# A change to a kernel

A Trainium2 kernel in raw Bass. Each change is traced through the code before it is run; then its result is given, and at the end why.

## The kernel

This version passes the check below. Parts that the changes do not touch are left out, as marked.

~~~python
from contextlib import ExitStack
import numpy as np
import concourse.bass as bass
from concourse import mybir
F32 = mybir.dt.float32
BF16 = mybir.dt.bfloat16
I32 = mybir.dt.int32
ALU = mybir.AluOpType
ACT = mybir.ActivationFunctionType
AX = mybir.AxisListType
P = 128
B, S, D = 4, 1024, 128
H, DH = 16, 8
NT = S // P
NTILES = B * NT
HALF = 512
FF = 512
FC = FF // P
QUADS = H // 4
ROWS = 64
VW = 32
# ... lines 22 to 25 left out
Q_PARTS, K_PARTS = {"hi": 0, "mid": 1, "lo": 2}, {"hi": 2, "mid": 1, "lo": 0}
PAIRED = ((0, slice(0, 3 * DH), slice(0, 3 * DH)), (3 * DH, slice(0, 2 * DH), slice(DH, 3 * DH)),
          (5 * DH, slice(0, DH), slice(2 * DH, 3 * DH)))
NE = 8
# ... lines 30 to 32 left out
SLOTS = SLOT_TILES * P
ALL_SLOTS = NE * SLOTS
NO_SLOT = ALL_SLOTS
ROW = D + 2
BUFS = 3
# ... lines 38 to 40 left out
def linker(engine, semaphore, base):
    count = [0]
# ... lines 43 to 48 left out
class Space:
    def __init__(self, nc):
        self.nc, self.stack = nc, ExitStack()
    def __enter__(self):
        self.stack.__enter__()
        return self
    def __exit__(self, *e):
        return self.stack.__exit__(*e)
    def sb(self, name, shape, dt=F32):
        return self.stack.enter_context(self.nc.sbuf_tensor(name, shape, dt))
    def psum(self, name):
        return self.stack.enter_context(self.nc.psum_tensor(name, [P, 8, HALF], F32))
    def sem(self, name):
        return self.stack.enter_context(self.nc.semaphore(name))
class Groups:
    def __init__(self, m):
        self.q, self.k = m.sb("q_groups", [P, QUADS, 2, S], BF16), m.sb("k_groups", [P, QUADS, 2, S], BF16)
        self.zeroed = m.sem("groups_zeroed")
        self.loaded = [m.sem(f"groups_loaded{s}") for s in range(QUADS)]
        self.masks = [m.sb(n, [P, 2, P], BF16) for n in ("chooseB", "hideB", "hide_laterB")]
        self.masks_loaded = m.sem("masks_loaded")
    def load_masks(self, sp, A):
        for t, name in zip(self.masks, ("choose", "hide", "hide_later")):
            sp.dma_start(t[:], A[name]).then_inc(self.masks_loaded, 16)
    def clear(self, engine, t):
        engine.memset(t[:, :, :, :].rearrange("p s a f -> p (s a f)").bitcast(F32), 0.0).then_inc(self.zeroed, 1)
    def load_first(self, sp, A, b, s):
        for half in range(2):
# ... lines 77 to 80 left out
        for half in range(2):
# ... lines 82 to 86 left out
class SecondLayer:
    def __init__(self, m, kept_until):
        self.w_out, self.w_proj, self.w_vg = m.sb("w_outC", [P, D]), m.sb("w_projC", [P, 4, P]), m.sb("w_vgC", [P, 2, P])
        self.w_router, self.b_router = m.sb("w_routerC", [P, NE]), m.sb("b_routerC", [P, NE])
        self.ident, self.same_head = m.sb("identC", [P, P]), m.sb("same_headC", [P, P])
        self.tables = m.sb("tablesC", [P, 4, S])
        self.eps, self.power, self.warm = m.sb("epsC", [P, NT]), m.sb("powC", [P, NT]), m.sb("warmC", [P, NT])
# ... lines 94 to 100 stand in the diff
        self.x1, self.xn = m.sb("x1C", [P, NT, D]), m.sb("xnC", [P, NT, D])
        names = ("const init den_loaded rden_ready rden_stored in_loaded heads_loaded gated head_ready s_done x1_half x1_ready stats "
                 "moments var_ready rstd_ready xn_ready turned xnT_ready").split()
        self.sems = {"x1_stored": kept_until.x1_stored, **{n: m.sem(n + "C") for n in names}}
    def consts(self):
        return [(self.w_out, "w_outT"), (self.w_proj, "w_proj1"), (self.w_router, "w_routerT"), (self.w_vg, "w_vg1"),
                (self.tables, "tables1"), (self.same_head, "same_head")]
    def load_u(self, sp, A, b):
        sp.dma_start(self.u[:, :, :], A["u"][b + 1].rearrange("(t p) c -> p t c", p=P)).then_inc(self.sems["in_loaded"], 16)
    def load_x(self, sp, A, b):
        sp.dma_start(self.x[:, :, :], A["x"][b].rearrange("(t p) c -> p t c", p=P)).then_inc(self.sems["in_loaded"], 16)
    def load_heads(self, sp, A, b):
# ... lines 113 to 118 stand in the diff
        self.heads_stored, self.slots_cleared = [m.sem(f"out_storedB{c}") for c in range(2)], m.sem("slots_clearedB")
        self.second_stored, self.x1_stored = [m.sem(f"storedC{i}") for i in range(2)], m.sem("x1_storedC")
        self.inside_stored, self.diag_stored = ([m.sem(f"{n}_storedD{i}") for i in range(2)] for n in ("out", "diag"))
        self.sums_stored = [m.sem(f"sums_storedD{s}") for s in range(QUADS)]
    def wait_rows(self, engine):
        for i in range(2):
            engine.wait_ge(self.rows_stored[i], 16 * 15 * (B // 2))
# ... lines 126 to 137 stand in the diff
        for i in range(2):
            engine.wait_ge(self.inside_stored[i], 64 * B * QUADS // 2)
            engine.wait_ge(self.diag_stored[i], 16 * 2 * B * QUADS)
class TokenOrder:
    def __init__(self, m):
        self.causal, self.before, self.rank = m.sb("causalD", [P, P]), m.sb("beforeR", [P, P], BF16), m.sb("rankR", [P, NE])
        self.loaded = m.sem("constR")
# ... lines 145 to 147 left out
class ExpertBuffers:
    def __init__(self, m):
        self.ident = m.sb("identE", [P, P])
        self.x = m.sb("xE", [P, BUFS, SLOT_TILES, ROW])
        self.fc1, self.fc2 = m.sb("fc1E", [P, BUFS, FF]), m.sb("fc2E", [P, BUFS, FC, D])
        self.b1, self.b2, self.ls = m.sb("b1E", [P, BUFS, FC]), m.sb("b2E", [P, BUFS, D]), m.sb("lsE", [P, BUFS, D])
        self.x_in, self.w_in = ([m.sem(f"{n}E{i}") for i in range(BUFS)] for n in ("x_in", "w_in"))
    def load_ident(self, sp, A):
        sp.dma_start(self.ident[:, :], A["ident"]).then_inc(self.x_in[0], 16)
    def load_x(self, sp, A, e):
        sp.dma_start(self.x[:, e % BUFS], A["slot_x"][e * SLOTS:(e + 1) * SLOTS, :].rearrange("(t p) c -> p t c", p=P)
                     ).then_inc(self.x_in[e % BUFS], 16)
    def load_weights(self, sp, A, e):
        i = e % BUFS
        for dst, src in ((self.fc1[:, i, :], A["fc1T"][e]), (self.b1[:, i, :], A["fc1_b"][e]), (self.fc2[:, i], A["fc2T"][e]),
                         (self.b2[:, i, :], A["fc2_b"][e:e + 1].broadcast_to((P, D))),
                         (self.ls[:, i, :], A["ls"][e:e + 1].broadcast_to((P, D)))):
            sp.dma_start(dst, src).then_inc(self.w_in[i], 16)
# ... lines 166 to 173 left out
def project_and_ffn(nc, A, groups, kept_until):
    LOW, HIGH = slice(0, P // 2), slice(P // 2, P)
    with Space(nc) as m:
# ... lines 177 to 186 left out
        stat, mom, held = m.sb("statA", [P, NT, 6]), m.sb("momA", [P, NT, 2]), m.sb("heldA", [P, 1])
# ... lines 188 to 190 left out
        roped, rest = m.sb("ropedA", [P, 2, S]), m.sb("restA", [P, 2, S])
# ... lines 192 to 195 left out
        hi, mid, lo = (m.sb(n, [P, 2, 2, S], BF16) for n in ("hiA", "midA", "loA"))
        vaug = m.sb("vaugA", [P, 2, NT, H, VW])
        u = m.sb("uA", [P, 2, NT, D])
        loaded, ready = m.sem("constA"), m.sem("initA")
        x_loaded, stats, moments = m.sem("x_loadedA"), m.sem("statsA"), m.sem("momentsA")
# ... lines 201 to 205 left out
        hi_ready, rest_ready = m.sem("hi_readyA"), m.sem("rest_readyA")
        mid_ready, lo_ready = m.sem("mid_readyA"), m.sem("lo_readyA")
        h_done, gelu_done, u_done, u_ready = (m.sem(n) for n in ("h_doneA", "gelu_doneA", "u_doneA", "u_readyA"))
        stored, aug_stored = kept_until.rows_stored, m.sem("aug_storedA")
# ... lines 210 to 212 left out
        halves = [slice(half * HALF, half * HALF + HALF) for half in range(2)]
# ... lines 214 to 219 left out
                def store_parts(b, name, part):
                    for j, (layer, rows) in enumerate((("q0", Q_ROWS), ("k0", K_ROWS))):
                        for r in rows[name]:
                            sp.dma_start(A[layer][b, DH * r:DH * r + DH].rearrange("r h s -> (r h) s"),
                                         part[:, b % 2, j, :]).then_inc(stored[b % 2], 16)
# ... lines 225 to 480 left out
def attention(nc, A, groups, second, kept_until):
    NQ = B * QUADS
# ... lines 483 to 497 left out
    AHEAD, DELAY = 16, 4
    RING, BANKS = 4, 3
    LAG, DEEP = 5, 16
    def stream(x):
        first = [(x + 2, g) for g in range(AHEAD)]
        after = [(x + 1, g) for g in range(AHEAD, UNITS)] + first[:DELAY] + [(x + 1, None)] + first[DELAY:]
        return [u for u in after if u[0] < NQ]
    prologue = [(0, g) for g in range(AHEAD)] + stream(-1)
    order = prologue + [u for x in range(NQ) for u in stream(x)]
# ... lines 507 to 512 left out
    with Space(nc) as m:
        ps = m.psum("psB")
        mxb = [ps[:, i, :] for i in range(RING)]
        st = [ps[:, RING + i, :] for i in range(BANKS)]
        pv = ps[:, 7, :]
        ident, g2 = second.ident, second.sems
        choose, hide, hide_later = groups.masks
        q, k, in_loaded = groups.q, groups.k, groups.loaded
        mx, mx2 = m.sb("mxB", [P, 2, 2, 2, NT]), m.sb("mx2B", [P, 2, 2, 2, NT // 2])
# ... lines 522 to 528 stand in the diff
        st_done, exp_done, pv_done = (m.sem(n) for n in ("st_doneB", "exp_doneB", "pv_doneB"))
        out_kept, out_stored = m.sem("out_keptB"), kept_until.heads_stored
# ... lines 531 to 534 left out
        halves = [slice(HALF * i, HALF * i + HALF) for i in range(2)]
        fours = [slice(4 * i, 4 * i + 4) for i in range(2)]
        half = [slice(ROWS * i, ROWS * i + ROWS) for i in range(2)]
        with nc.Block() as block:
            @block.sync
            def _(sp):
                def load(x):
# ... lines 542 to 544 left out
                    sp.dma_start(v[:, s, :, :], A["v0"][b].rearrange("p (t f) -> p t f", t=NT)[
                        :, :, s * 4 * VW:(s + 1) * 4 * VW]).then_inc(in_loaded[s], 16)
                def place(x):
                    for part in range(2):
# ... lines 549 to 559 stand in the diff
                    sp.dma_start(second.den[:, b, :], A["o0"][b, :, DH, :].rearrange("h (c i) -> h c i", i=P)
                                 ).then_inc(g2["den_loaded"], 16)
# ... lines 562 to 566 left out
                kept_until.wait_rows(sp)
# ... lines 568 to 572 left out
                for x in range(NQ):
# ... lines 574 to 585 left out
                    else:
# ... lines 587 to 593 left out
                        second.load_x(sp, A, 1)
# ... lines 595 to 601 stand in the diff
                        second.load_heads(sp, A, 0)
                    if x + QUADS < NQ:
                        sp.wait_ge(pv_done, SLOTS_B * (x + 1))
                        load(x + QUADS)
            @block.vector
            def _(dve):
                def reciprocals(b):
                    dve.wait_ge(g2["den_loaded"], 16 * (b + 1))
                    nc.vector.reciprocal(second.rden[:, b, :], second.den[:, b, :]).then_inc(g2["rden_ready"], 1)
                for n, (x, g) in enumerate(order):
                    if n == AHEAD:
                        nc.vector.memset(empty[:, :, 0:D + 1], 0.0).then_inc(emptied, 1)
                        nc.vector.memset(empty[:, :, D + 1], float(2 * N)).then_inc(emptied, 1)
                    par = x % 2
                    if (x, g) == (SCALED, None):
# ... lines 617 to 643 left out
                x1, gate, xn, stat, mom, rstd = second.x1, second.gate, second.xn, second.stat, second.mom, second.rstd
# ... lines 645 to 696 left out
            def _(act):
                def keep(x, c):
# ... lines 699 to 705 stand in the diff
                nc.scalar.activation(second.warm[:, :], second.eps[:, :], ACT.Exp)
                for x in range(NQ):
                    for e, (j, heads) in enumerate(steps):
                        n = UNITS * x + e
                        w = slot_width(j) * len(heads)
                        if n >= DEEP:
                            act.wait_ge(pv_done, read_up_to(n - DEEP))
                        act.wait_ge(st_done, n + 1)
                        nc.scalar.activation(probs[:, n % DEEP, 0:w], st[n % BANKS][:, 0:w], ACT.Exp,
                                             scale=DH ** -0.5).then_inc(exp_done, 1)
# ... lines 716 to 725 left out
            def _(pe):
# ... lines 727 to 733 left out
                def for_maximum(x, g):
# ... lines 735 to 743 left out
                    def score(i):
                        hq = heads[i]
# ... lines 746 to 757 left out
                def for_products(x, e):
# ... lines 759 to 767 left out
                    def score(i):
                        hq = heads[i]
# ... lines 770 to 832 left out
                for x in range(NQ):
                    todo = stream(x)
                    pe.wait_ge(neg_placed[x % 2], PLACED * (x // 2 + 1))
                    for e, (j, heads) in enumerate(steps):
# ... lines 837 to 846 left out
                        if x == NQ - 1 and e == PROJECT_AT:
                            output_projection()
                        if x == NQ - 1 and e == TURN_AT:
                            turn_rows()
# ... lines 851 to 857 stand in the diff
        w_router, b_router, same_head = second.w_router, second.b_router, second.same_head
# ... lines 859 to 869 stand in the diff
        names = ("shift_ready projected vg_done v_kept g_kept router_done logits_ready terms_ready roped_ready hi_ready rest_ready mid_ready "
                 "lo_ready k_roped k_turned k_kept sum_done state_ready inter_done inter_kept").split()
        g = {**second.sems, **{n: m.sem(n + "C") for n in names}}
        stored = kept_until.second_stored
        STORES = SECOND_STORES
        LOADS = 16 * 2
        halves = [slice(half * HALF, half * HALF + HALF) for half in range(2)]
# ... lines 877 to 879 left out
        with nc.Block() as block:
# ... lines 881 to 886 stand in the diff
                sp.dma_start(A["rden"][B - 1].rearrange("h (c i) -> h c i", i=P), rden[:, B - 1, :]).then_inc(g["rden_stored"], 16)
                order.load(sp, A)
                def pair(it, last):
                    x1_out = [[as_held(A[n][bass.ds(it * 2 + i + 1, 1)]) for n in ("x1", "xn1")]
# ... lines 891 to 895 left out
                    k_rows = [{n: split_rows(A["k1"], it * 2 + i, r) for n, r in K_PARTS.items()} for i in range(2)]
                    count = [{n: in_register(sp, turn(it, i)(per, extra)) for n, per, extra in (
                        ("v_kept", 2, 2), ("x1_ready", 2, 4), ("g_kept", 2, 2),
                        ("xn_ready", NT, 2 * NT), ("hi_ready", 2, 2), ("mid_ready", 2, 2), ("lo_ready", 2, 2),
# ... lines 900 to 906 stand in the diff
                        for s in range(GROUPS_AHEAD):
                            groups.load_second(sp, A, 0, s)
# ... lines 909 to 912 left out
                    for i in range(2):
# ... lines 914 to 916 left out
                        sp.wait_ge(g["v_kept"], count[i]["v_kept"])
                        sp.dma_start(vd[i], v[:, i]).then_inc(stored[i], 16)
                        if not last:
                            sp.wait_ge(g["x1_ready"], count[i]["x1_ready"])
                            second.load_u(sp, A, b + 2)
                            second.load_x(sp, A, b + 2)
                        if not last or i == 0:
                            sp.wait_ge(g["xn_ready"], count[i]["xn_ready"])
                            sp.dma_start(x1_out[i][0], x1[:, :, :]).then_inc(g["x1_stored"], 16)
                            sp.dma_start(x1_out[i][1], xn[:, :, :]).then_inc(g["x1_stored"], 16)
                        sp.wait_ge(g["g_kept"], count[i]["g_kept"])
                        sp.dma_start(gd[i], gate1[:, i]).then_inc(stored[i], 16)
                        sp.wait_ge(g["hi_ready"], count[i]["hi_ready"])
# ... lines 930 to 939 stand in the diff
                    pair(it, False)
                pair(B // 2 - 1, True)
            @block.vector
            def _(dve):
                nc.vector.memset(state[:, 0, :], 0.0).then_inc(g["init"], 1)
                for i in range(2):
                    dve.sem_inc(stored[i], 1)
                dve.sem_inc(g["x1_stored"], 1)
                dve.sem_inc(g["logits_ready"], 1)
                def heads(at):
                    dve.wait_ge(g["heads_loaded"], at(LOADS, LOADS))
                    for half, c in enumerate(halves):
                        nc.vector.tensor_tensor(headT[:, c], oT[:, c], scale[:, c], ALU.mult).then_inc(g["head_ready"], 1)
# ... lines 953 to 971 left out
                def pair(it, last):
# ... lines 973 to 1005 left out
            def _(pool):
# ... lines 1007 to 1018 left out
                def pair(it, last):
                    for i in range(2):
                        at = turn(it, i)
                        def rope(half):
# ... lines 1023 to 1025 left out
                            for j, ready in ((1, "k_roped"), (0, "roped_ready")):
                                nc.gpsimd.tensor_tensor(roped[:, j, halves[half]], terms[:, half, 2 * j, :],
                                                        terms[:, half, 2 * j + 1, :], ALU.add).then_inc(g[ready], 1)
                        rope(0)
                        if not last or i == 0:
                            deviation(turn(it, i + 1))
                        rope(1)
# ... lines 1033 to 1044 stand in the diff
                pair(B // 2 - 1, True)
# ... lines 1046 to 1052 stand in the diff
                    nc.scalar.copy(xnT[:, i, halves[half]], ps[:, half, :]).then_inc(g["xnT_ready"], 1)
                def pair(it, last):
                    for i in range(2):
# ... lines 1056 to 1065 stand in the diff
                            nc.scalar.activation(gate[:, :, :], u[:, :, :], ACT.Silu).then_inc(g["gated"], 1)
                        act.wait_ge(stored[i], it * (16 * STORES) + 1)
                        for half, t4 in enumerate(fours):
# ... lines 1069 to 1181 left out
def routing(nc, A, m, counts, L, order):
    TK = 2 * NTILES
    before, rank, loaded = order.before, order.rank, order.loaded
# ... lines 1185 to 1191 left out
    first = m.sb("firstR", [P, 2, NTILES])
# ... lines 1193 to 1202 left out
    weight = m.sb("weightR", [P, 2, NTILES])
# ... lines 1204 to 1218 left out
    def choose(dve, counts_read, counts_at):
# ... lines 1220 to 1250 left out
        for kk in range(2):
# ... lines 1252 to 1328 left out
        ready()
# ... lines 1330 to 1338 stand in the diff
    COUNT_AT = 2 * SLOTS_D
    FIRST_SCATTER, SCATTERS = 3, 6
    wide = [(hq, t) for t in (7, 6, 5) for hq in range(4)]
# ... lines 1342 to 1346 left out
        half = (i + 1) % 2
# ... lines 1348 to 1351 left out
    with Space(nc) as m:
# ... lines 1353 to 1356 left out
        causal, loaded = order.causal, order.loaded
        ones = m.sb("onesD", [P, VW])
        q, k, in_loaded = groups.q, groups.k, groups.loaded
# ... lines 1360 to 1367 stand in the diff
        score_filled, score_read = m.sem("score_filledD"), m.sem("score_readD")
# ... lines 1369 to 1375 stand in the diff
        IN_BEFORE, IN = 16 * 5 * B, 16 * 4 * len(PAIRED)
        def diag_before(group):
            return 4 * (group // 2) - (1 if group % 2 == 0 else 0)
# ... lines 1379 to 1382 left out
        with nc.Block() as block:
            @block.sync
            def _(sp):
                def load_values(b):
                    sp.dma_start(v[:, b % 2, :, 0:D], A["v1"][b].rearrange("p (t c) -> p t c", c=D)).then_inc(v_loaded[b % 2], 16)
# ... lines 1388 to 1400 stand in the diff
                            expert.load_weights(sp, A, e)
                    if n == BANKS - 6:
                        sp.wait_ge(scattered, 16 * 2 * NT * B)
                        for e in range(BUFS):
# ... lines 1405 to 1423 stand in the diff
                        sp.wait_ge(po_done, 2 * n)
                        load_values(n // (4 * QUADS) + 1)
            @block.vector
            def _(dve):
# ... lines 1428 to 1454 left out
                for g in range(NQ):
                    b, s = divmod(g, QUADS)
                    if b:
                        dve.wait_ge(sums_stored[s], 16 * b)
# ... lines 1459 to 1470 left out
            @block.gpsimd
# ... lines 1472 to 1487 stand in the diff
                    scatter(i)
                pool.wait_ge(scattered, 16 * 2 * NT * B)
            @block.scalar
            def _(act):
                def add_wide(n, s, hq, t):
                    act.wait_ge(score_filled, n + 1)
                    src, unit = score[n % SCORE_RING][:, 0:P * t], 4 * (t - 1) + hq
                    nc.scalar.activation(src, src, ACT.Abs, accum_out=sums[:, s, unit:unit + 1]).then_inc(score_read, 1)
                def keep_counts(n):
                    act.wait_ge(score_filled, n + 1)
                    nc.scalar.copy(counts[:, :, :].rearrange("p b f -> p (b f)"), score[n % SCORE_RING]).then_inc(score_read, 1)
# ... lines 1499 to 1505 left out
                def keep_bank(n):
                    group = n // 4
# ... lines 1508 to 1533 left out
            def _(pe):
# ... lines 1535 to 1548 left out
                def piece_parts(n):
                    half, pair, units = pieces[n % PIECES]
                    return len(units) if units else 4
                def piece_part(n, s, i):
                    half, pair, units = pieces[n % PIECES]
# ... lines 1554 to 1558 left out
                    else:
                        hq, t = units[i]
# ... lines 1561 to 1580 left out
                def diagonal_sums(n):
                    group, pair = divmod(n - 1, 2)
                    if pair == 0:
                        g, later = divmod(group, 2)
# ... lines 1585 to 1594 left out
                for beat in range(AHEAD + 3 * BANKS + 2):
                    g, j = divmod(beat, SLOTS_D)
                    b, s = divmod(g, QUADS)
                    if g < NQ:
# ... lines 1599 to 1604 left out
                        hq, t = wide[j]
# ... lines 1606 to 1618 left out
                    if beat >= AHEAD:
                        bank, step = divmod(beat - AHEAD, 3)
                        if step == 0 and bank < BANKS:
                            inside(2 * bank)
# ... lines 1623 to 1629 stand in the diff
    GELUS = 2 * FC
    with Space(nc) as m:
# ... lines 1632 to 1642 left out
        sums, diag = m.sb("sumsE", [P, 2, QUADS, U, 4]), m.sb("diagE", [P, 2, P])
        gate1 = m.sb("gate1E", [P, 2, NT, D])
        outT = m.sb("outTE", [P, S])
# ... lines 1646 to 1655 stand in the diff
        y_biased, y_scaled, shared_ready, z_ready = (m.sem(n) for n in ("y_biasedE", "y_scaledE", "shared_readyE", "z_readyE"))
# ... lines 1657 to 1662 left out
        moe_ready, silued, prod_ready, done, stored = (m.sem(n) for n in ("moe_readyE", "siluedE", "prod_readyE", "doneE", "storedE"))
        WEIGHTS, RETS, SENT, DEN_STEPS, RET_STEPS = 16 * 5, 16 * 5, 16 * SLOT_TILES, 4, 9
        with nc.Block() as block:
            @block.sync
            def _(sp):
# ... lines 1668 to 1674 left out
                def load_rows(b):
# ... lines 1676 to 1681 stand in the diff
                load_retention(1)
                for e in range(NE):
# ... lines 1684 to 1690 left out
                    if e == 4:
                        for b in range(B):
                            sp.dma_start(x1[:, b], A["x1"][b].rearrange("p (t c) -> p t c", c=D)).then_inc(x1_loaded, 16)
# ... lines 1694 to 1704 left out
            def _(pool):
                for e in range(NE):
                    for t in range(SLOT_TILES):
                        pool.wait_ge(z_ready, SLOT_TILES * e + t + 1)
                        pool.indirect_dma_start(A["back"], bass.IndirectOffsetOnAxis(ap=to[:, e % 2, t:t + 1], axis=0),
                                                z[:, e % 2, t, :], None, bounds_check=2 * N - 1,
                                                oob_is_err=False).then_inc(sent[e % 2], 16)
# ... lines 1712 to 1795 left out
            def _(dve):
# ... lines 1797 to 1880 left out
                def last_expert():
                    e = NE - 1
                    i, at, first = e % BUFS, e % 2, 2 * e
# ... lines 1884 to 1917 left out
                def result(b):
                    dve.wait_ge(gated_ready, b + 1)
                    for half, t4 in enumerate(fours):
                        dve.wait_ge(silued, 2 * b + half + 1)
                        V.tensor_tensor(rows[1][:, b, t4, :], gated[:, b, t4, :], gate[:, b % 2, t4, :], ALU.mult).then_inc(prod_ready, 1)
                    for half, t4 in enumerate(fours):
                        dve.wait_ge(prod_ready, 2 * b + half + 1)
                        V.tensor_tensor(res[:, b, t4, :], rows[1][:, b, t4, :], x1[:, b, t4, :], ALU.add).then_inc(done, 1)
# ... lines 1926 to 1931 left out
def program(nc, A):
# ... lines 1933 to 1945 stand in the diff
    i = np.arange(S, dtype=f)
    d = np.arange(DH)
    sign = np.where(d % 2 == 0, -1.0, 1.0)
    ang0 = np.minimum(i, 255)[:, None] * (10000.0 ** (-2.0 * (d // 2) / DH))[None, :]
    rows = lambda a: np.tile(a.T, (H, 1))
# ... lines 1951 to 1979 left out
def layouts(inp):
# ... lines 1981 to 1986 left out
    q1, k1, v1, g1 = (t["L1_attn_W" + n] for n in "qkvg")
# ... lines 1988 to 2011 left out
    A = {n: nc.dram_tensor(n, a.shape, mybir.dt.from_np(a.dtype), kind="ExternalInput").ap() for n, a in arrays.items()}
    for n, (shape, dt) in SCRATCH.items():
        A[n] = nc.dram_tensor(n, shape, dt).ap()
# ... lines 2015 to 2024 left out
~~~

## The check

Each version is built for the chip and then run in the instruction-level simulator with its race detector on. The run must end, and the outputs must be finite and agree with the reference within bounds. A version can fail by a data race, a semaphore race, a deadlock, NaN or inf, wrong values, a read of memory that it has not written, or a refusal by the build. The simulator fills memory that was never written with NaN and refuses most reads of bytes that still belong to an earlier tile.

## Change 1, to the kernel above

~~~diff
--- before.py
+++ after.py
@@ -94,7 +94,7 @@
         self.den, self.rden = m.sb("denC", [P, B, P]), m.sb("rdenC", [P, B, P])
         self.oT, self.scale = m.sb("oTC", [P, S]), m.sb("scaleC", [P, S])
         self.x, self.u, self.gate = m.sb("xC", [P, NT, D]), m.sb("uC", [P, NT, D]), m.sb("gateC", [P, NT, D])
-        self.headT = m.sb("headTC", [P, S])
+        self.headT, self.last_out = m.sb("headTC", [P, S]), m.sb("last_outC", [P, HALF])
         self.stat, self.mom, self.held = m.sb("statC", [P, NT, 6]), m.sb("momC", [P, NT, 2]), m.sb("heldC", [P, 1])
         self.var, self.rstd = m.sb("varC", [P, NT]), m.sb("rstdC", [P, NT])
         self.xnT = m.sb("xnTC", [P, 2, S])
@@ -113,6 +113,28 @@
         for dst, src in ((self.oT, A["o0"][b, :, 0:DH, :]), (self.scale, A["rden"][b][:, None, :].broadcast_to((H, DH, S)))):
             sp.dma_start(dst[:, :], src).then_inc(self.sems["heads_loaded"], 16)
 HEAD_STORES, SECOND_STORES = 16 * 4, 6 + 3
+def store_heads(sp, A, x, c, held, stored):
+    b, s = divmod(x, QUADS)
+    for hq in range(4):
+        sp.dma_start(A["o0"][b, 4 * s + hq, :, c * HALF:(c + 1) * HALF], held[VW * hq:VW * hq + 2 * DH, :]).then_inc(stored[c], 16)
+class LastParts:
+    def __init__(self, m):
+        self.held = m.sb("last_parts", [P, 2 * 2 * NT * ROW])
+        self.rest = self.held[:, 0:2 * S].rearrange("p (j s) -> p j s", j=2)
+        self.mid, self.lo = (self.held[:, i * S:i * S + S].bitcast(BF16).rearrange("p (j s) -> p j s", j=2) for i in (2, 3))
+        self.ready, self.stored = m.sem("last_lo_ready"), m.sem("last_parts_stored")
+    def rows(self):
+        return [self.held[:, i * 2 * NT * ROW:(i + 1) * 2 * NT * ROW].rearrange("p (k t c) -> p k t c", k=2, t=NT) for i in range(2)]
+    def results(self):
+        return self.held[:, 0:B * NT * D].rearrange("p (b t c) -> p b t c", b=B, t=NT)
+    def form_lo(self, nc):
+        for j in range(2):
+            ins = nc.gpsimd.tensor_tensor(self.lo[:, j, :], self.rest[:, j, :], self.mid[:, j, :], ALU.subtract)
+        ins.then_inc(self.ready, 1)
+    def store(self, sp, A, name, part):
+        for layer, parts in (("q1", Q_PARTS), ("k1", K_PARTS)):
+            r, j = DH * parts[name], 0 if layer == "q1" else 1
+            sp.dma_start(A[layer][B - 1, :, r:r + DH, :].rearrange("h d s -> (h d) s"), part[:, j, :]).then_inc(self.stored, 16)
 class KeptUntil:
     def __init__(self, m):
         self.rows_stored = [m.sem(f"storedA{i}") for i in range(2)]
@@ -126,12 +148,15 @@
     def wait_heads(self, engine):
         for c in range(2):
             engine.wait_ge(self.heads_stored[c], HEAD_STORES * B * QUADS)
+    def wait_heads_but_last(self, engine):
+        for c in range(2):
+            engine.wait_ge(self.heads_stored[c], HEAD_STORES * (B * QUADS - c))
     def wait_slots(self, engine):
         engine.wait_ge(self.slots_cleared, 16 * (NE + 2 * NTILES // 4))
     def wait_second(self, engine):
         engine.wait_ge(self.x1_stored, 32 * B + 1)
         for i in range(2):
-            engine.wait_ge(self.second_stored[i], 16 * SECOND_STORES * (B // 2) + 1)
+            engine.wait_ge(self.second_stored[i], 16 * (SECOND_STORES * (B // 2) - 4 * i) + 1)
     def wait_retention(self, engine):
         for s in range(QUADS):
             engine.wait_ge(self.sums_stored[s], 16 * B)
@@ -522,7 +547,7 @@
         neg = m.sb("negB", [64, 2, P], BF16)
         parts, top = m.sb("partsB", [P, 2, 2, 32]), m.sb("topB", [P, 2, 32], BF16)
         empty = m.sb("emptyB", [P, SLOT_TILES, ROW])
-        out = m.sb("outB", [P, 2, HALF])
+        out = [m.sb("outB", [P, HALF]), second.last_out]
         v = m.sb("vB", [P, QUADS, NT, 4 * VW])
         probs = m.sb("probsB", [P, DEEP, HALF])
         loaded, emptied, slots_cleared = m.sem("constB"), m.sem("emptiedB"), kept_until.slots_cleared
@@ -549,11 +574,8 @@
                         sp.dma_start(q[AUG + part:AUG + part + ROWS + 1:ROWS, x % QUADS, :, :],
                                      neg[32 * part:32 * part + 32, x % 2, :]).then_inc(neg_placed[x % 2], 16)
                 def store(x, c):
-                    b, s = divmod(x, QUADS)
                     sp.wait_ge(out_kept, 2 * x + c + 1)
-                    for hq in range(4):
-                        sp.dma_start(A["o0"][b, 4 * s + hq, :, c * HALF:(c + 1) * HALF],
-                                     out[VW * hq:VW * hq + 2 * DH, c, :]).then_inc(out_stored[c], 16)
+                    store_heads(sp, A, x, c, out[c], out_stored)
                 def load_dens(b):
                     for c in range(2):
                         sp.wait_ge(out_stored[c], STORED * QUADS * (b + 1))
@@ -595,7 +617,8 @@
                         sp.wait_ge(g2["xn_ready"], NT)
                         for name, held in (("x1", second.x1), ("xn1", second.xn)):
                             sp.dma_start(A[name][0].rearrange("p (t c) -> p t c", c=D), held[:, :, :]).then_inc(g2["x1_stored"], 16)
-                    store(x, 1)
+                    if x + 1 < NQ:
+                        store(x, 1)
                     if x == SCALED:
                         sp.wait_ge(g2["rden_stored"], 16)
                         second.load_x(sp, A, 0)
@@ -699,7 +722,7 @@
                     act.wait_ge(pv_done, SLOTS_B * x + (4 if c == 0 else SLOTS_B))
                     if x:
                         act.wait_ge(out_stored[c], STORED * x)
-                    nc.scalar.copy(out[:, c, :], pv).then_inc(out_kept, 1)
+                    nc.scalar.copy(out[c][:, :], pv).then_inc(out_kept, 1)
                 act.wait_ge(g2["in_loaded"], 16)
                 nc.scalar.activation(second.gate[:, :, :], second.u[:, :, :], ACT.Silu).then_inc(g2["gated"], 1)
                 act.wait_ge(g2["init"], 2)
@@ -851,7 +874,7 @@
                     assert not todo
                 for y in waiting:
                     products(*y)
-def between_layers(nc, A, groups, L, second, order, kept_until):
+def between_layers(nc, A, groups, L, second, order, kept_until, last_parts):
     with Space(nc) as m:
         ps = m.psum("psC")
         ident, tables, w_proj, w_vg, w_out = second.ident, second.tables, second.w_proj, second.w_vg, second.w_out
@@ -859,11 +882,12 @@
         eps, power, den, rden = second.eps, second.power, second.den, second.rden
         oT, scale, x, u, gate, headT, x1 = second.oT, second.scale, second.x, second.u, second.gate, second.headT, second.x1
         stat, mom, held, var, rstd, xn, xnT = (second.stat, second.mom, second.held, second.var, second.rstd, second.xn, second.xnT)
-        hi, mid, lo = (m.sb(n, [P, 2, 2, S], BF16) for n in ("hiC", "midC", "loC"))
+        hi = [m.sb(f"hiC{i}", [P, 2, S], BF16) for i in range(2)]
+        mid, lo = [m.sb("midC", [P, 2, S], BF16), last_parts.mid], [m.sb("loC", [P, 2, S], BF16), last_parts.lo]
         v, gate1 = m.sb("vC", [P, 2, NT, D]), m.sb("gate1C", [P, 2, NT, D])
         inter = m.sb("interC", [P, 2, S])
         terms = m.sb("termsC", [P, 2, 4, HALF])
-        roped, rest = m.sb("ropedC", [P, 2, S]), m.sb("restC", [P, 2, S])
+        roped, rest = m.sb("ropedC", [P, 2, S]), last_parts.rest
         k_tok = m.sb("k_tokC", [P, NT, P])
         state = m.sb("stateC", [P, NT, P])
         shift = m.sb("shiftC", [P, NT])
@@ -881,6 +905,7 @@
             @block.sync
             def _(sp):
                 as_held = lambda ap: ap.rearrange("a p (t c) -> p (a t) c", c=D)
+                store_heads(sp, A, B * QUADS - 1, 1, second.last_out, kept_until.heads_stored)
                 kept_until.wait_heads(sp)
                 sp.dma_start(den[:, B - 1, :], A["o0"][B - 1, :, DH, :].rearrange("h (c i) -> h c i", i=P)).then_inc(g["den_loaded"], 16)
                 sp.wait_ge(g["rden_ready"], B)
@@ -900,7 +925,7 @@
                         ("inter_kept", 2, 3))} for i in range(2)]
                     def store_parts(i, name, part):
                         for j, rows in ((0, q_rows[i]), (1, k_rows[i])):
-                            sp.dma_start(rows[name], part[:, i, j, :]).then_inc(stored[i], 16)
+                            sp.dma_start(rows[name], part[i][:, j, :]).then_inc(stored[i], 16)
                     if last:
                         sp.wait_ge(stored[0], 16 * STORES + 1)
                         sp.wait_ge(groups.zeroed, 4)
@@ -930,10 +955,11 @@
                         store_parts(i, "hi", hi)
                         if b + 3 < B:
                             load_heads(b + 3)
-                        sp.wait_ge(g["mid_ready"], count[i]["mid_ready"])
-                        store_parts(i, "mid", mid)
-                        sp.wait_ge(g["lo_ready"], count[i]["lo_ready"])
-                        store_parts(i, "lo", lo)
+                        if not last or i == 0:
+                            sp.wait_ge(g["mid_ready"], count[i]["mid_ready"])
+                            store_parts(i, "mid", mid)
+                            sp.wait_ge(g["lo_ready"], count[i]["lo_ready"])
+                            store_parts(i, "lo", lo)
                         sp.wait_ge(g["inter_kept"], count[i]["inter_kept"])
                         sp.dma_start(nd[i], inter[:, i, :]).then_inc(stored[i], 16)
                 for it in range(B // 2 - 1):
@@ -1033,12 +1059,12 @@
                         for half, c in enumerate(halves):
                             pool.wait_ge(g["hi_ready"], at(2, half + 1))
                             for j in range(2):
-                                ins = nc.gpsimd.tensor_tensor(rest[:, j, c], roped[:, j, c], hi[:, i, j, c], ALU.subtract)
+                                ins = nc.gpsimd.tensor_tensor(rest[:, j, c], roped[:, j, c], hi[i][:, j, c], ALU.subtract)
                             ins.then_inc(g["rest_ready"], 1)
-                        for half, c in enumerate(halves):
+                        for half, c in enumerate(halves if not last or i == 0 else ()):
                             pool.wait_ge(g["mid_ready"], at(2, half + 1))
                             for j in range(2):
-                                ins = nc.gpsimd.tensor_tensor(lo[:, i, j, c], rest[:, j, c], mid[:, i, j, c], ALU.subtract)
+                                ins = nc.gpsimd.tensor_tensor(lo[i][:, j, c], rest[:, j, c], mid[i][:, j, c], ALU.subtract)
                             ins.then_inc(g["lo_ready"], 1)
                 for it in range(B // 2 - 1):
                     pair(it, False)
@@ -1046,7 +1072,7 @@
             @block.scalar
             def _(act):
                 act.sem_inc(g["inter_kept"], 1)
-                kept_until.wait_heads(act)
+                kept_until.wait_heads_but_last(act)
                 kept_until.wait_slots(act)
                 def columns(at, i, half):
                     act.wait_ge(g["turned"], at(2, half + 1))
@@ -1056,10 +1082,10 @@
                         at, ahead = turn(it, i), turn(it, i + 1)
                         def first_part(half):
                             act.wait_ge(g["roped_ready"], at(2, half + 3))
-                            nc.scalar.copy(hi[:, i, :, halves[half]], roped[:, :, halves[half]]).then_inc(g["hi_ready"], 1)
+                            nc.scalar.copy(hi[i][:, :, halves[half]], roped[:, :, halves[half]]).then_inc(g["hi_ready"], 1)
                         def second_part(half):
                             act.wait_ge(g["rest_ready"], at(2, half + 1))
-                            nc.scalar.copy(mid[:, i, :, halves[half]], rest[:, :, halves[half]]).then_inc(g["mid_ready"], 1)
+                            nc.scalar.copy(mid[i][:, :, halves[half]], rest[:, :, halves[half]]).then_inc(g["mid_ready"], 1)
                         if not last or i == 0:
                             act.wait_ge(g["in_loaded"], ahead(LOADS, LOADS))
                             act.wait_ge(g["x1_half"], at(2, 2))
@@ -1330,9 +1356,28 @@
         V.tensor_tensor(flat2[3], flat2[2], keep[:, :], ALU.mult).then_inc(routed, 1)
         yield
     return exponentials, count_tokens, choose, index, weight, routed
-def retention(nc, A, groups, L, order, expert, kept_until):
+BANKS_KEPT = 8
+class LastBanks:
+    def __init__(self, m):
+        self.out, self.sums = m.sb("outD", [P, BANKS_KEPT, HALF]), m.sb("sumsD", [P, QUADS, 4 * (NT - 1)])
+    def store_inside(self, sp, A, g, stored):
+        b, s, first = g // QUADS, g % QUADS, 4 * (g % 2)
+        for hq in range(4):
+            sp.dma_start(A["o1"][b, 4 * s + hq].rearrange("r (j i) -> r j i", j=4),
+                         self.out[VW * hq:VW * hq + DH, first:first + 4, 0:2 * P]).then_inc(stored[g % 2], 16)
+    def store_diagonal(self, sp, A, n, stored):
+        group, pair = divmod(n - 1, 2)
+        b, s, c = group // (2 * QUADS), group // 2 % QUADS, group % 2
+        sp.dma_start(A["diag"][b, s, 4 * c:4 * c + 4, 2 * P * pair:2 * P * pair + 2 * P],
+                     self.out[0:P:VW, n % BANKS_KEPT, 2 * P:4 * P]).then_inc(stored[n // 4 % 2], 16)
+    def store_sums(self, sp, A, g, stored):
+        b, s = divmod(g, QUADS)
+        sp.dma_start(A["sums"][b, s], self.sums[:, s, :]).then_inc(stored[s], 16)
+    def rows(self):
+        return self.out[:, :, :].rearrange("p n f -> p (n f)").rearrange("p (b t c) -> p b t c", b=B, t=NT)
+def retention(nc, A, groups, L, order, expert, kept_until, last_parts, last_banks):
     SLOTS_D, PIECES = 12, 18
-    SCORE_RING, PIECE_RING, DEEP, DEEP_ABS, BANKS_KEPT = 2, 3, 8, 12, 8
+    SCORE_RING, PIECE_RING, DEEP, DEEP_ABS = 2, 3, 8, 12
     NQ = B * QUADS
     BANKS = NT * NQ // 2
     AHEAD = 4
@@ -1360,8 +1405,8 @@
         v = m.sb("vD", [P, 2, NT, D + VW - DH])
         kept = m.sb("keptD", [P, DEEP, 4 * P])
         counts = m.sb("countsD", [P, 2, HALF])
-        x, token = m.sb("xD", [P, B, 2, NT, ROW]), m.sb("tokenD", [P, B, 2 * NT])
-        out = m.sb("outD", [P, BANKS_KEPT, HALF])
+        x, token = [m.sb(f"xD{b}", [P, 2, NT, ROW]) for b in range(2)] + last_parts.rows(), m.sb("tokenD", [P, B, 2 * NT])
+        out, sums = last_banks.out, last_banks.sums
         absd = m.sb("absD", [P, DEEP_ABS, 4 * P])
         exponentials, count_tokens, choose, index, weight, routed = routing(nc, A, m, counts, L, order)
         cleared, v_loaded = m.sem("clearedD"), [m.sem(f"v_loadedD{i}") for i in range(2)]
@@ -1369,7 +1414,6 @@
         piece_filled, piece_read = m.sem("piece_filledD"), m.sem("piece_readD")
         po_done = m.sem("po_doneD")
         abs_dve, abs_act = m.sem("abs_dveD"), m.sem("abs_actD")
-        sums = m.sb("sumsD", [P, QUADS, 4 * (NT - 1)])
         bank_done, bank_kept = m.sem("bank_doneD"), m.sem("bank_keptD")
         out_stored, diag_stored, sums_stored = kept_until.inside_stored, kept_until.diag_stored, kept_until.sums_stored
         x_loaded, scatter_step, scattered = m.sem("x_loadedD"), m.sem("scatter_stepD"), m.sem("scatteredD")
@@ -1388,13 +1432,18 @@
                 load_values(0)
                 for s in range(GROUPS_AHEAD, QUADS):
                     groups.load_second(sp, A, 0, s)
+                last_parts.store(sp, A, "mid", last_parts.mid)
                 kept_until.wait_second(sp)
                 load_values(1)
                 sp.dma_start(token[:, :, :], A["token"].rearrange("b p k -> p b k")).then_inc(x_loaded, 16)
                 for b in range(B):
+                    if b == 2:
+                        sp.wait_ge(last_parts.ready, 1)
+                        last_parts.store(sp, A, "lo", last_parts.lo)
+                        sp.wait_ge(last_parts.stored, 64)
                     for kk in range(2):
-                        sp.dma_start(x[:, b, kk, :, 0:D], A["xn1"][b].rearrange("p (t c) -> p t c", c=D)).then_inc(x_loaded, 16)
-                for n in range(BANKS + 1):
+                        sp.dma_start(x[b][:, kk, :, 0:D], A["xn1"][b].rearrange("p (t c) -> p t c", c=D)).then_inc(x_loaded, 16)
+                for n in range(BANKS):
                     if n == BANKS - 8:
                         expert.load_ident(sp, A)
                         for e in range(BUFS):
@@ -1405,19 +1454,14 @@
                             expert.load_x(sp, A, e)
                     sp.wait_ge(bank_kept, n + 1)
                     if n:
-                        group, pair = divmod(n - 1, 2)
-                        b, s, c = group // (2 * QUADS), group // 2 % QUADS, group % 2
-                        sp.dma_start(A["diag"][b, s, 4 * c:4 * c + 4, 2 * P * pair:2 * P * pair + 2 * P],
-                                     out[0:P:VW, n % BANKS_KEPT, 2 * P:4 * P]).then_inc(diag_stored[n // 4 % 2], 16)
-                    if n % 4 == 3:
+                        last_banks.store_diagonal(sp, A, n, diag_stored)
+                    if n % 4 == 3 and n + 1 < BANKS:
                         g = n // 4
-                        b, s, first = g // QUADS, g % QUADS, 4 * (g % 2)
-                        for hq in range(4):
-                            sp.dma_start(A["o1"][b, 4 * s + hq].rearrange("r (j i) -> r j i", j=4),
-                                         out[VW * hq:VW * hq + DH, first:first + 4, 0:2 * P]).then_inc(out_stored[g % 2], 16)
+                        b, s = divmod(g, QUADS)
+                        last_banks.store_inside(sp, A, g, out_stored)
                         sp.wait_ge(score_read, scores_before(SLOTS_D * (g + 1)))
                         sp.wait_ge(piece_read, PIECES * (g + 1))
-                        sp.dma_start(A["sums"][b, s], sums[:, s, :]).then_inc(sums_stored[s], 16)
+                        last_banks.store_sums(sp, A, g, sums_stored)
                         if b + 1 < B:
                             groups.load_second(sp, A, b + 1, s)
                     if n % (4 * QUADS) == 0 and n and n // (4 * QUADS) + 1 < B:
@@ -1472,16 +1516,18 @@
             def _(pool):
                 nc.gpsimd.memset(v[:, :, :, D:], 0.0).then_inc(cleared, 1)
                 nc.gpsimd.memset(ones[:, :], 1.0).then_inc(cleared, 1)
+                last_parts.form_lo(nc)
                 def label_rows():
                     pool.wait_ge(x_loaded, 16 * (1 + 2 * B))
                     pool.wait_ge(routed, 2)
-                    nc.gpsimd.tensor_copy(x[:, :, :, :, D], weight[:, :, :].rearrange("p k (b t) -> p b k t", b=B)).then_inc(scatter_step, 1)
-                    nc.gpsimd.tensor_copy(x[:, :, :, :, D + 1], token[:, :, :].rearrange("p b (k t) -> p b k t", k=2)).then_inc(scatter_step, 1)
-                    pool.wait_ge(scatter_step, 2)
+                    for b in range(B):
+                        nc.gpsimd.tensor_copy(x[b][:, :, :, D], weight[:, :, NT * b:NT * b + NT]).then_inc(scatter_step, 1)
+                        nc.gpsimd.tensor_copy(x[b][:, :, :, D + 1], token[:, b, :].rearrange("p (k t) -> p k t", k=2)).then_inc(scatter_step, 1)
+                    pool.wait_ge(scatter_step, 2 * B)
                 def scatter(i):
                     b, kk, t = i // (2 * NT), i // NT % 2, i % NT
                     pool.indirect_dma_start(A["slot_x"], bass.IndirectOffsetOnAxis(ap=index[:, kk, NT * b + t:NT * b + t + 1], axis=0),
-                                            x[:, b, kk, t, :], None, bounds_check=ALL_SLOTS - 1, oob_is_err=False).then_inc(scattered, 16)
+                                            x[b][:, kk, t, :], None, bounds_check=ALL_SLOTS - 1, oob_is_err=False).then_inc(scattered, 16)
                 label_rows()
                 for i in range(2 * NT * B):
                     pool.wait_ge(piece_read, PIECES * FIRST_SCATTER + PIECES // SCATTERS * i + 1)
@@ -1623,7 +1669,7 @@
                             inside(2 * bank + 1)
                         if step == 1 and bank:
                             diagonal_sums(bank)
-def experts_and_finish(nc, A, groups, expert, kept_until):
+def experts_and_finish(nc, A, groups, expert, kept_until, last_parts, last_banks):
     PART = SLOTS // 2
     U = NT - 1
     RING = 3
@@ -1646,10 +1692,10 @@
         den, rden = m.sb("denE", [P, NT, H]), m.sb("rdenE", [P, NT, H])
         ret, sq, normed = (m.sb(n, [P, NT, D]) for n in ("retE", "sqE", "normedE"))
         ms, root, rms, square = (m.sb(n, [P, NT * H]) for n in ("msE", "rootE", "rmsE", "squareE"))
-        gated, x1 = m.sb("gatedE", [P, B, NT, D]), m.sb("x1E", [P, B, NT, D])
+        gated, x1 = m.sb("gatedE", [P, B, NT, D]), last_banks.rows()
         rows = [t[:, :, :, :].rearrange("p s a f -> p (s a f)").bitcast(F32).rearrange("p (b t c) -> p b t c", b=B, t=NT)
                 for t in (groups.q, groups.k)]
-        gate, res = m.sb("gateE", [P, 2, NT, D]), m.sb("resE", [P, B, NT, D])
+        gate, res = m.sb("gateE", [P, 2, NT, D]), last_parts.results()
         x1_loaded = m.sem("x1_loadedE")
         side_in = [m.sem(f"side_inE{i}") for i in range(2)]
         turned, xT_ready, h_done, gelu_done, y_done = (m.sem(n) for n in ("turnedE", "xT_readyE", "h_doneE", "gelu_doneE", "y_doneE"))
@@ -1676,6 +1722,9 @@
                     for kk in range(2):
                         back = A["back"][kk * N + b * S:kk * N + (b + 1) * S, :]
                         sp.dma_start(rows[kk][:, b], back.rearrange("(p t) c -> p t c", p=P)).then_inc(rows_in[b], 16)
+                last_banks.store_inside(sp, A, B * QUADS - 1, kept_until.inside_stored)
+                last_banks.store_sums(sp, A, B * QUADS - 1, kept_until.sums_stored)
+                last_banks.store_diagonal(sp, A, B * QUADS * NT // 2, kept_until.diag_stored)
                 load_retention(0, slice(0, 4))
                 kept_until.wait_retention(sp)
                 load_retention(0, slice(4, 5))
@@ -1933,13 +1982,15 @@
     with Space(nc) as m:
         groups, order, logits, kept_until = Groups(m), TokenOrder(m), m.sb("logits", [P, NTILES, NE]), KeptUntil(m)
         project_and_ffn(nc, A, groups, kept_until)
-        with Space(nc) as n:
-            second = SecondLayer(n, kept_until)
-            attention(nc, A, groups, second, kept_until)
-            between_layers(nc, A, groups, logits, second, order, kept_until)
-        expert = ExpertBuffers(m)
-        retention(nc, A, groups, logits, order, expert, kept_until)
-        experts_and_finish(nc, A, groups, expert, kept_until)
+        with Space(nc) as later:
+            last_parts = LastParts(later)
+            with Space(nc) as n:
+                second = SecondLayer(n, kept_until)
+                attention(nc, A, groups, second, kept_until)
+                between_layers(nc, A, groups, logits, second, order, kept_until, last_parts)
+            expert, last_banks = ExpertBuffers(later), LastBanks(later)
+            retention(nc, A, groups, logits, order, expert, kept_until, last_parts, last_banks)
+            experts_and_finish(nc, A, groups, expert, kept_until, last_parts, last_banks)
 def constants():
     bf16 = mybir.dt.np(BF16)
     f = np.float64
~~~

### Trace

1. Hunks in order.
 - `SecondLayer` gains `last_out` [P,512] F32.
 - New `store_heads` and `LastParts`. The latter has `held` of 4160 F32, views `rest`, `mid`, `lo`, `rows()`, `results()`, and semaphores `ready` and `stored`.
 - `wait_heads_but_last` is new, and the `wait_second` count changes.
 - Attention: `out` becomes a list, and the c=1 store of x=15 moves to the start of `between_layers`.
 - `between_layers`: `hi`, `mid`, `lo` are split per i. `mid[1]`, `lo[1]` and `rest` live in `last_parts`. For the last i=1, the mid store, the lo computation and the lo store are dropped.
 - `retention`: new `LastBanks`; `x` is a list of four; mid and lo stores and `form_lo` are added; the loop runs to `BANKS`; the stores of g=15 and n=64 move out.
 - `experts_and_finish`: the three moved stores are added; `x1` and `res` become views.
 - `program`: a new Space `later` encloses these.

2. Does the moved head store read finished bytes? `keep(15,1)` writes `out[1]`, which is `second.last_out`. The store used to wait `out_kept >= 32`. It is now issued in the next `nc.Block()` on sp, after the scalar stream of the previous block has ended. The kernel already carries compute results such as `second.xnT` across that boundary, while DMA completions travel in `kept_until` semaphores. `last_out` lies in `SecondLayer`, so nothing of `between_layers` lies over it. Then `kept_until.wait_heads(sp)` needs 64*16=1024 on both semaphores: c=0 has 16 stores in attention, c=1 has 15 plus this one. It closes with no cycle, since sp itself issues the store first.

3. Can act's 64*15=960 on `heads_stored[1]` be met by a mixture of increments? `keep(15,1)` has run `act.wait_ge(out_stored[c], STORED * x)` with x=15. With `STORED` as 64 per x, matching `HEAD_STORES`, the value was already 960 before x=15's store could issue. There is no mixture.

4. Second-layer counts. Each i issues v, gate1, hi(2), mid(2), lo(2), inter = 9. The last i=1 issues 5. `16 * (9*2 - 4*i) + 1` gives 289 and 225, and actual totals are 1+16*18=289 and 1+16*14=225. The scalar wait `stored[1] >= 145` before the it=1 work still covers the it=0 stores that read `mid[1]` and `lo[1]`.

5. Views of `held`: 2*2*8*130=4160 words. `rest` is 0:2048, `mid` 2048:3072 (2048 bf16), `lo` 3072:4096, and `results` 0:4096. Rows are 0:2080 and 2080:4160. All are inside. Who writes before `form_lo`? Pool writes `rest` for both halves in the last i=1 (that loop is kept), and act writes `mid[1]` in `second_part`. The block ends before retention. The old lo store finished by step 4. Operand types match the former subtract.

6. Overwriting `last_parts` with x rows. For b=2, sp waits `ready >= 1`, set by the second of two in-order Pool subtracts. Each Q7 core finishes its share of the first before the second, so both reads are over. The lo stores follow, then `stored >= 64`: mid 2*16 + lo 2*16 = 64. The x loads for b=2 and 3 come after that. Pool reaches `form_lo` after two memsets without waits, so there is no cycle. Group loads for batch 3 come later on sp, so their rows of q1 and k1 have landed.

7. Is the address of the new stores the same as before? j=0 goes to q1 and j=1 to k1, with r = 8*part, as `store_parts` pairs them. `split_rows` is left out. The order (h, d) agrees with `np.tile(a.T, (H, 1))` and with the `o0` load into `oT`. One operand is new in form: `A[layer][B - 1, :, r:r + DH, :].rearrange("h d s -> (h d) s")` merges h over d, where d is a slice of the row axis. Whether the builder accepts that merge, or `split_rows` uses it, is not shown. It stays open as a possible refusal.

8. Early writes in retention before `wait_second` include Pool's memset of `v` and `ones`, and `load_values(0)`. The layout moved, so the offsets matter, counted in bytes after `logits`, assuming a stack allocator. `v` starts after 16640 + expert (15920+1560T) + 16832 + 128 = 49520+1560T and has 9728 bytes, where T is `SLOT_TILES`. In the old lifetime x1 begins near 77030, before it are x, u, gate, headT, last_out and xnT, none with a pending store. T up to 11 is clear. T is not printed. `kept` now falls over x1/xn and possibly hi. Its writers' opening waits are in left-out lines, but `out` and `absd` already lay over stored buffers of that phase before the change, so some wait must exist there, though its position is unseen.

9. Labels: `x[b][:, :, :, D]` is [P,2,8], as are `weight[:, :, 8b:8b+8]` and the split token. Eight increments meet `2 * B` = 8. `x_loaded` is still 16*9=144. Scatter indexing is unchanged, and Pool waits for all scatters, so `res` over rows 2 and 3 is safe.

10. Bank loop: n=0..63. n=63 stores diag 63 and skips inside 15 and sums 15. The later block issues inside g=15 (slots 4..7), sums s=3 and diagonal n=64 (slot 0), then `wait_retention`. Inside: 8*64=512 each. Diag parity 0: 31 plus n=64 = 32, parity 1: 32; 32*16=512. Sums: 64. Bank 64 overwrites slot 0, whose inside store g=14 and diagonal 56 were issued in the loop. The deferred g=15 uses slots 4..7, which nothing rewrites. DVE's last sums wait is 16*3, issued before the deferred store. No wait in retention needs a deferred increment, as far as printed.

11. `x1` over `outD`: 8*512=4096=4*8*128. Its load is at e==4, after `wait_retention(sp)`. `load_retention(0, slice(0, 4))` stays before the wait and reads batch 0, whose stores were waited for in `retention`.

12. Space: `between_layers` is about 36128+158980=195108 bytes, and attention is around 180000; both are below about 208 KiB. The expert phase grows by 33472-32768=704 bytes; its total cannot be formed.

13. Attention buffers from `mxB` to `outB` moved up by about 18.7 KB relative to project_and_ffn's pending stores. `wait_rows(sp)` covers the loads that sp issues behind it; DVE's `empty` memset waits in part on lines left out. This stays open.

14. Weighing: every printed count and lifetime closes. The riskiest new access is the x load over `rest`, `mid` and `lo`, closed by `sp.wait_ge(last_parts.stored, 64)`. Residual risks are a race from shifted addresses in unseen lines, then the merged access pattern. The forecast is a pass.

Verdict before the run: it passes the check (chance of passing: 69 in 100).

### Result

The version was refused by the build.

~~~text
ValueError: Grouped output dimensions ["h", "d"] are not adjacent in the input
  line 1992, in program: retention(nc, A, groups, logits, order, expert, kept_until, last_parts, last_banks)
  line 1428, in retention: @block.sync
  line 1435, in _: last_parts.store(sp, A, "mid", last_parts.mid)
  line 137, in store: sp.dma_start(A[layer][B - 1, :, r:r + DH, :].rearrange("h d s -> (h d) s"), part[:, j, :]).then_inc(self.stored, 16)
~~~

## Trying a fix

Step 7 left this open. The operand takes `r:r + DH` out of the row axis, so a head's step spans its full row block, above the 8 rows kept, and "h" and "d" share no single step. The repair passes the unmerged view, as the `rden` store does with [H, 8, 128] from [P, 128].

~~~diff
--- before.py
+++ after.py
@@ -135,5 +135,5 @@
         for layer, parts in (("q1", Q_PARTS), ("k1", K_PARTS)):
             r, j = DH * parts[name], 0 if layer == "q1" else 1
-            sp.dma_start(A[layer][B - 1, :, r:r + DH, :].rearrange("h d s -> (h d) s"), part[:, j, :]).then_inc(self.stored, 16)
+            sp.dma_start(A[layer][B - 1, :, r:r + DH, :], part[:, j, :]).then_inc(self.stored, 16)
 class KeptUntil:
     def __init__(self, m):
~~~

The three-dimensional destination holds 16*8*1024 elements in (h, d, s) order, equal to the [P, S] source, and printed transfers already pair such shapes. Each call remains one DMA, so the four increments still meet `last_parts.stored` at 64, and no space changes. What weighs against a pass is the unprinted shape of `q1` and `k1`, and a race over shifted buffers in left-out lines that the refusal hid. Chance of passing: 75 in 100.

The patched version failed with a data race.

~~~text
RaceCondition: Single-core race (core 0)
WRITE(mxB) without proper synchronization with prior op READ(hiA) that updates storedA0 to 304, but this WRITE only waited on storedA0 >= 240. The prior op is SDMA packets on HWDGE queue of SP (qSPDynamicHW) engines 0,1,2,3,4,5,6,7,8,9,10,11,12,13,14,15 (#66 on engine 0).
Prior Instruction I-139 :  SP DMACopy out=[dt.bfloat16@q0_set+1900544:[[1024, 128], [1, 1024]]] in=[dt.bfloat16@hiA_set:[[4096, 128], [1, 1024]]] queue=qSPDynamicHW mode=Copy oob_is_err=True cce_op=AluOpType.bypass single_packet=False ant_dge_precooked=True  update:S[storedA0]+=16
Current Instruction I-1425 : DVE TensorReduce wait:S[max_doneB]>=1 out=[dt.float32@mxB_set+18:[[64, 128], [1, 1]]] in=[dt.float32@psB_set:[[4096, 128], [1, 384]]] op=AluOpType.max axis=AxisListType.X  update:S[max_readB]++1
~~~

### A second try, on top of the first

The refusal is gone; the race it hid now shows. `hiA`, of batch 2, is still being read by a store that lifts `storedA0` to 304; DVE has waited for 240 only, and its first reduction writes `mxB`. Change 1 set this off: `last_parts` (16640 bytes) and `last_out` (2048) precede attention's buffers, so `mxB` moved from about 66560 to 85248 bytes after `logits`, onto `hiA`. `wait_rows` is printed for sp only, and DVE's first writes do not hang on it. DVE needs its own wait before the loop. It covers all its writes, so it beats moving one buffer. In retention `keptD` moved likewise, from below `x1C` onto `x1C` and `xnC`; its writers' waits are unprinted, so DVE and ACT receive `wait_second` first.

~~~diff
--- before.py
+++ after.py
@@ -632,4 +632,5 @@
                     dve.wait_ge(g2["den_loaded"], 16 * (b + 1))
                     nc.vector.reciprocal(second.rden[:, b, :], second.den[:, b, :]).then_inc(g2["rden_ready"], 1)
+                kept_until.wait_rows(dve)
                 for n, (x, g) in enumerate(order):
                     if n == AHEAD:
@@ -1470,4 +1471,5 @@
             @block.vector
             def _(dve):
+                kept_until.wait_second(dve)
                 V = nc.vector
                 route = choose(dve, score_read, COUNT_AT + 1)
@@ -1536,4 +1538,5 @@
             @block.scalar
             def _(act):
+                kept_until.wait_second(act)
                 def add_wide(n, s, hq, t):
                     act.wait_ge(score_filled, n + 1)
~~~

DVE now waits for 480 on both row semaphores before it writes `mxB`, so every layer-0 store has read its source. Those stores, and the 289, 225 and 129 that `wait_second` asks, are issued in earlier blocks, so no wait closes a cycle, and no later increment touches these semaphores. The remaining risk is another shifted buffer written early by Pool, ACT or a load in left-out lines, or a fault in the last block not yet reached. Chance of passing: 66 in 100.

The patched version passed the check.

The run confirms both mends together, though it did not run on a chip. The two patches cure the refusal and the `mxB` race, but the second gives up the overlap of DVE's prologue with the last row stores. The retention waits, and the range that the try gives for `keptD`, rest on a guess, since `SLOT_TILES` and the writers' waits are unprinted. "every layer-0 store" is too wide: `wait_rows` counts `rows_stored`, while `aug_storedA` is separate.

## Why change 1 failed

Two dims of more than one element each group into one only where the outer step equals the inner step times the inner count after slicing; here that would need head planes of 8 rows, and they hold at least 24. The rule comes from the builder. Before the change, the moved stores went through `store_parts`, whose `split_rows` view this build had accepted.

The second fault follows another rule. SBUF that one block frees may still be the source of a DMA in flight, because the end of a block does not wait for the completions of the DMAs that sync issued. Each compute engine that writes there first must be ordered after the store, as by a wait on the store's full count, either its own or one it inherits from another engine. The wait on sp did not order DVE's prologue. Before the change the address protected it: the first maxima fell below the first-phase buffer whose store was still pending.

On a chip. The build refuses this version, so no program exists and nothing reaches a chip.

The trace in hindsight. Step 7 found the place and quoted the operand, yet left the merge open. The strides could have been worked out there: `r:r + DH` with `DH * parts[name]` up to 16 cuts 8 rows from a plane of at least 24. The step also set the operand beside the `o0` load without noting that this load leaves its sliced dims unmerged. Step 14 then ranked the open point below a possible race and forecast a pass.

Step 13 computed the shift of about 18.7 KB and looked only at the `empty` memset. DVE writes `mx` earlier than that, in the prologue, and there the second run found the race. Adding up `SecondLayer` and `last_parts` gives the new address of `mxB`. The printed lines do not place `hiA`, since part of the first phase's allocations is left out, so this lifetime had to be named as open. Step 14's sentence that every printed count and lifetime closes was therefore too strong. The patched version waits before the whole loop. Step 8 noted that T is not printed, so its clearance up to 11 was conditional, and it left the waits of the writers of `kept` unseen.

To carry over. When a change brings in a `rearrange` that groups dims of a sliced operand, check for each grouped pair of dims with more than one element each that the outer step equals the inner step times the inner count after slicing. When a change moves buffers to new addresses, take each engine's first write at its new address and find the wait that orders it after the DMAs that may still read or write there.
